# A change to a kernel

A Trainium2 kernel in raw Bass. Each change is traced through the code before it is run; then its result is given, and at the end why.

## The reference

~~~python
import numpy as np
import jax
import jax.numpy as jnp
def _softmax(x, axis=-1):
    return jax.nn.softmax(x, axis=axis)
def _gelu(x):
    return jax.nn.gelu(x, approximate=True)
def _silu(x):
    return jax.nn.silu(x)
def _sigmoid(x):
    return jax.nn.sigmoid(x)
def _layernorm(x, axis=-1, eps=1e-05):
    m = jnp.mean(x, axis=axis, keepdims=True)
    v = jnp.var(x, axis=axis, keepdims=True)
    return (x - m) / jnp.sqrt(v + eps)
def _scatter_add(tgt, idx, src, axis=0):
    return tgt.at[idx].add(src)
def _segment_sum(src, seg, n):
    return jax.ops.segment_sum(src, seg, n)
kernel_name = 'mk_gnn_preln_d1_gnn_r8_11b4d7'
def setup_inputs(seed: int=0):
    np.random.seed(seed)
    _w = jnp.asarray
    def _rec_inputs():
        import jax
        import jax.numpy as jnp
        _gk = jax.random.key(seed)
        x = -0.0003713 + 1 * jax.random.normal(jax.random.fold_in(_gk, 1), (12500, 128), jnp.float32)
        src = jax.random.randint(jax.random.fold_in(_gk, 2), (200000,), 0, 12500, jnp.int32)
        dst = jax.random.randint(jax.random.fold_in(_gk, 3), (200000,), 0, 12500, jnp.int32)
        _o = jnp.argsort(dst, stable=True)
        src = src[_o]
        dst = dst[_o]
        return (x, src, dst)
    x, src, dst = _rec_inputs()
    def _L0_gnn_setup():
        import jax, jax.numpy as jnp
        import numpy as np
        N_NODES, N_EDGES, D_FEAT = (12500, 62500, 128)
        key = jax.random.key(seed)
        k1, k2, k3, k4 = jax.random.split(key, 4)
        feat = jax.random.normal(k1, (N_NODES, D_FEAT), dtype=jnp.float32)
        W = jax.random.normal(k2, (D_FEAT, 2 * D_FEAT), dtype=jnp.float32) * 0.05
        b = jnp.zeros((D_FEAT,), dtype=jnp.float32)
        src = jax.random.randint(k3, (N_EDGES,), 0, N_NODES)
        dst = jax.random.randint(k4, (N_EDGES,), 0, N_NODES)
        return {'feat': feat, 'W': W, 'b': b, 'src': src, 'dst': dst}
    _L0_gnn_all = _L0_gnn_setup()
    _L0_gnn_in = {k: v for k, v in _L0_gnn_all.items() if k in ('W', 'b')}
    del _L0_gnn_all
    return {'x': x, 'src': src, 'dst': dst, 'L0_gnn_W': _L0_gnn_in['W'], 'L0_gnn_b': _L0_gnn_in['b']}
def reference(x, src, dst, L0_gnn_W, L0_gnn_b):
    import jax
    import jax.numpy as jnp
    def _L0_gnn_ref(feat, W, b, src, dst):
        import jax, jax.numpy as jnp
        import numpy as np
        N_NODES, N_EDGES, D_FEAT = (12500, 62500, 128)
        N = feat.shape[0]
        degs = jax.ops.segment_sum(jnp.ones(dst.shape, dtype=feat.dtype), dst, num_segments=N)
        norm = jnp.maximum(degs, 1.0) ** (-0.5)
        edge_in = jnp.concatenate([feat[dst], feat[src]], axis=-1)
        msg = edge_in @ W.T + b
        msg = (norm[src] * norm[dst])[:, None] * msg
        return jax.ops.segment_sum(msg, dst, num_segments=N)
    h = jnp.maximum(_layernorm(x, axis=-1), 0.0)
    x = x + _L0_gnn_ref(h, L0_gnn_W, L0_gnn_b, src, dst)
    return x
_drawn_inputs = setup_inputs
def setup_inputs(seed=0):
    import zlib
    import numpy as np
    out = dict(_drawn_inputs(seed))
    spreads = {'L0_gnn_b': (0.0, 0.1)}
    factors = {}
    for name, (base, spread) in spreads.items():
        noise = np.random.default_rng([zlib.crc32(name.encode()), seed]).standard_normal(out[name].shape)
        drawn = base * np.exp(spread * noise) if base else spread * noise
        out[name] = jnp.asarray(drawn.astype(out[name].dtype))
    for name, factor in factors.items():
        out[name] = (out[name] * factor).astype(out[name].dtype)
    return out
~~~

## The kernel

This version passes the check below. Parts that the changes do not touch are left out, as marked.

~~~python
import concourse.bass as bass
from concourse import mybir
from contextlib import ExitStack
def gnn_layer(nc, x, src, dst, W, b, out):
    f32, bf16, i32 = mybir.dt.float32, mybir.dt.bfloat16, mybir.dt.int32
    ALU = mybir.AluOpType
    ACT = mybir.ActivationFunctionType
    AX = mybir.AxisListType
    N, D = x.shape
    E = src.shape[0]
    P = 128
    TILES = -(-N // P)
    LAST_ROWS = N - (TILES - 1) * P
    SPC = 16
    STEP_E = SPC * P
    STEPS = -(-E // STEP_E)
    CH = STEPS * SPC
    REAL_CH = -(-E // P)
    LAST_CH = REAL_CH - (STEPS - 1) * SPC
    FULL_ROWS = E // STEP_E
    LIST_LOADS = 48 if FULL_ROWS >= 16 else 32
    TAIL_E = E - FULL_ROWS * STEP_E
    NPC = N * P // E
    GC = 8
    GROUPS = CH // GC
    WIN = P
    BACK = (WIN - NPC) // 2
    GW = WIN + NPC * (GC - 1)
    PAD = P // 2
    COLS = TILES * P + 2 * PAD
    ROW = D + 4
    EPS = 1e-5
    FAR = -32768.0
    BATCHES = 7
    PASSES = 7
    CUTS = [0] + [TILES // PASSES * (i + 1) - 1 for i in range(PASSES - 1)] + [TILES]
    ORDER = [6, 5, 0, 1, 2, 3, 4]
    EARLY = [6, 5]
    STAT_GROUPS = [(CUTS[5], CUTS[7]), (CUTS[0], CUTS[2]), (CUTS[2], CUTS[4]), (CUTS[4], CUTS[5])]
    DB, DA = 16, 12
    CB = 4
    PC = CH // PASSES
    PW = (PC // GC - 1) * 4 + DA
    HOT_PASSES = [(0, 2), (2, 4), (4, 6), (6, 7)]
    HPC = 2 * PC
    Q = COLS // DB
    ES = 6 if STEPS > 40 else 1
    EC, EG = ES * SPC, ES * SPC // GC
    ET = -(-((EG - 1) * NPC * GC - BACK + GW) // P)
    LATE = ES + EG + 2
    assert ET == ES + 1 and LATE + ET < STEPS - 1
    BOUNDS = [ES, ES + 1, ES + 2, ES + 3] + ([ES + EG - 1, ES + EG] if ES > 1 else []) + [ES + EG + 1, LATE, LATE + ET, STEPS - 1, STEPS]
    BOUNDS = sorted(set(BOUNDS))
    TQ = P // DB
    assert D == P and NPC == 8 and STEPS == TILES and TILES % PASSES == 0 and CH == PASSES * PC
    assert E % P == P // 2 and PAD % DB == 0
    assert PAD + TILES * P <= COLS and (GROUPS - 1) * NPC * GC + PAD - BACK + GW <= COLS
    row_of = lambda a, t, k: a[t * P:(t + k) * P, :].rearrange("(t p) d -> p t d", p=P)
    table = nc.dram_tensor("table", (TILES * P, ROW), f32, kind="Internal").ap()
    ctx = ExitStack()
    with ctx:
        sb = lambda name, shape, dt: ctx.enter_context(nc.sbuf_tensor(name, shape, dt))
        sem = lambda name: ctx.enter_context(nc.semaphore(name))
        banks = [ctx.enter_context(nc.psum_tensor(f"bank{i}", [P, 512], f32)) for i in range(8)]
        AG = sb("AG", [P, max(COLS, TILES * ROW)], f32)
        SR = sb("SR", [P, COLS], f32)
        EX = sb("EX", [P, EC * ROW], f32)
        xrows = AG[:, 0:TILES * ROW].rearrange("p (t r) -> p t r", r=ROW)
        xall, H = xrows[:, :, 0:D], xrows
        ER = EX[:, :].rearrange("p (j r) -> p j r", r=ROW)
        SP_ROW = 96
        GO = sb("GO", [P, SPC * (ROW + WIN)], f32)
        raw0 = EC * ROW - 3 * STEP_E
        FREE = raw0 // ROW
        src_raw, src_f, digits_raw = (EX[0:STEPS, raw0 + i * STEP_E:raw0 + (i + 1) * STEP_E] for i in range(3))
        dst_raw, dst_f = (GO[0:STEPS, i * STEP_E:(i + 1) * STEP_E] for i in range(2))
        dst_raw, src_raw = dst_raw.bitcast(i32), src_raw.bitcast(i32)
        b_raw = digits_raw[:, 0:STEP_E // 2].bitcast(bf16)
# ... lines 79 to 87 left out
        ident = sb("ident", [P, P], f32)
        w_in = sb("w_in", [P, 2 * D], f32)
        wT = sb("wT", [P, 2 * D], f32)
        brow = sb("brow", [1, D + 1], f32)
# ... lines 92 to 108 left out
        pick = sb("pick", [64, 2 * P - DB], f32)
        step_node = sb("step_node", [P, STEPS], f32)
        chunk_node = sb("chunk_node", [P, SPC], f32)
        row_i = sb("row_i", [64, 1], i32)
        counting = sb("counting", [P, Q + PW * (CB + 1)], f32)
        cnt = counting[0:64, 0:Q]
        part = counting[0:64, Q:Q + PW]
        own = counting[0:64, Q + PW:Q + PW * (CB + 1)].rearrange("p (q c) -> p q c", c=CB)
        deg_sb = sb("deg_sb", [P, P], f32)
        deg = sb("deg", [P, TILES], f32)
        root = sb("root", [P, TILES], f32)
        norm = sb("norm", [P, TILES], f32)
        idx = sb("idx", [P, SPC], i32)
        G = GO[:, 0:SPC * ROW].rearrange("p (j r) -> p j r", r=ROW)
        OH = GO[:, SPC * ROW:SPC * (ROW + WIN)].rearrange("p (j n) -> p j n", n=WIN)
        waste = GO[:, 0:CH // 2].bitcast(bf16)
        h_st = sb("h_st", [P, ROW], f32)
        x_st = sb("x_st", [P, D], f32)
        a_st = sb("a_st", [P, P], f32)
        s_st = sb("s_st", [1, P], f32)
        hT = sb("hT", [P, P], f32)
        t1 = sb("t1", [P, D], f32)
        o_st = sb("o_st", [P, D], f32)
        grel = sb("grel", [P, GC], f32)
        early_raw, early_f = a_st[0:EC, :].bitcast(i32), hT[0:EC, :]
        early_idx = sb("early_idx", [P, EC], i32)
        tile_i = x_st[:, 0:EC].bitcast(i32)
        tile_f = deg_sb[:, 0:EC]
        wide = first[:, 0:GC * P]
        at_place = wide.bitcast(f32)
        early_oh = counting[:, 0:GC * WIN].rearrange("p (j n) -> p j n", n=WIN)
        found = stats[:, :, :].rearrange("p t k -> p (t k)")[:, 0:GC // 2 * TILES].rearrange("p (j t) -> p j t", t=TILES)
        e_stats = sb("e_stats", [P, GC, 6], f32)
        e_mean2, e_dif, e_var, e_std, e_rstd, e_norm, e_scl, e_off = (
            sb(f"e_{name}", [P, GC], f32) for name in ("mean2", "dif", "var", "std", "rstd", "norm", "scl", "off"))
        scr = SR[:, :]
        digit_b = scr[:, 0:CH // 2].bitcast(bf16)
        digit_a = scr[:, CH // 2:CH].bitcast(bf16)
        hot_b = scr[:, CH:CH + DB * HPC // 2].bitcast(bf16).rearrange("p (m v c) -> p m v c", m=HPC // CB, c=CB)
        o0 = CH + DB * HPC // 2
        hot_a = scr[:, o0:o0 + DA * HPC // 2].bitcast(bf16).rearrange("p (m v c) -> p m v c", m=HPC // CB, c=CB)
        o0 += DA * HPC // 2
        b_i, a_i = (scr[0:STEPS, o0 + i * STEP_E:o0 + (i + 1) * STEP_E].bitcast(i32) for i in range(2))
        n_i, lo_i, hi_i = (scr[:, i * CH:(i + 1) * CH].bitcast(i32) for i in range(3))
        lo_f, hi_f = (scr[:, i * CH:(i + 1) * CH] for i in range(3, 5))
# ... lines 154 to 168 left out
        src_float = sem("src_float")
        w_turned = sem("w_turned")
        w_ready = sem("w_ready")
        dst_turned = sem("dst_turned")
# ... lines 173 to 224 left out
        e_hot = sem("e_hot")
        e_used = sem("e_used")
        e_added = sem("e_added")
        consts_float = sem("consts_float")
        root_ready = sem("root_ready")
        var_ready = sem("var_ready")
        std_ready = sem("std_ready")
        ln_ready = sem("ln_ready")
        table_done = sem("table_done")
        sums_clear = sem("sums_clear")
        idx_ready = sem("idx_ready")
        waited = sem("waited")
        landed = [sem(f"landed{i}") for i in range(SPC)]
        hot = sem("hot")
        chunk_used = sem("chunk_used")
        group_added = sem("group_added")
        h_loaded = sem("h_loaded")
        x_loaded = sem("x_loaded")
        h_turned = sem("h_turned")
        hT_ready = sem("hT_ready")
        staged = sem("staged")
        fin_mm = sem("fin_mm")
        t1_done = sem("t1_done")
        out_ready = sem("out_ready")
        stored = sem("stored")
        SUM_A, SUM_B, SUM_E, LOOK, TURN, SELF, FIN, NODES = banks
        agg_ps = [SUM_A, SUM_B, SUM_E]
        s_ps = [bank[:, 256:512] for bank in agg_ps]
        def wait_prior(eng, what, value):
            if not (isinstance(value, int) and value == 0):
                eng.wait_ge(what, value)
        def walk(eng, step):
            for a, b in zip(BOUNDS, BOUNDS[1:]):
                if b - a == 1:
                    step(a, a)
                else:
                    with eng.Fori(a, b) as i:
                        step(i, a)
        look_group = lambda i, a: i - ES if a < ES + EG else None
        sum_group = lambda i, a: i - ES - 1 if ES < a <= ES + EG else None
        add_group = lambda i, a: i - ES - 2 if ES + 2 <= a < LATE else None
        done_tile = lambda i, a: i - 2 if a - 2 >= ET else None
        late_tile = lambda i, a: i - LATE if LATE <= a < LATE + ET else None
        def order(i, a):
            if a < LATE:
                return i - 2 - ET
            return LATE - 2 - ET + 2 * (i - LATE) if a < LATE + ET else i - 2
        def next_order(i, a):
            return order(i, a) + (2 if late_tile(i, a) is not None else 1)
        def rows_of(t):
            return LAST_ROWS if isinstance(t, int) and t == TILES - 1 else P
        def flag_value(eng):
            eng.wait_ge(flag_ready, 1)
            return eng.value_load(flag_i[0:1, 0:1], min_val=0, max_val=1)
        block = ctx.enter_context(nc.Block())
        @block.sync
        def _(sp):
            def load_list(raw, lst, list_in, pads):
                k = FULL_ROWS // 16 * 16
                if k:
                    sp.dma_start(raw[0:k, :], lst[0:k * STEP_E].rearrange("(s e) -> s e", e=STEP_E)).then_inc(list_in, 16)
                sp.wait_ge(edge_pads, pads)
                sp.dma_start(raw[k:FULL_ROWS, :], lst[k * STEP_E:FULL_ROWS * STEP_E].rearrange("(s e) -> s e", e=STEP_E)).then_inc(list_in, 16)
                sp.dma_start(raw[FULL_ROWS:STEPS, 0:TAIL_E], lst[FULL_ROWS * STEP_E:E].rearrange("(s e) -> s e", s=1)).then_inc(list_in, 16)
            sp.dma_start(early_raw, src[0:EC * P].rearrange("(c e) -> c e", e=P)).then_inc(early_in, 16)
            load_list(dst_raw, dst, dst_in, 1)
            for i in ORDER:
                t0, t1 = CUTS[i], min(CUTS[i + 1], TILES - 1)
                sp.dma_start(xall[:, t0:t1, :], row_of(x, t0, t1 - t0)).then_inc(x_in[i], 16)
                if t1 == TILES - 1:
                    sp.wait_ge(consts, 2)
                    sp.dma_start(xall[0:LAST_ROWS, TILES - 1, :], x[(TILES - 1) * P:N, :]).then_inc(x_in[i], 16)
                if i == 6:
                    load_list(src_raw, src, src_in, 2)
            sp.dma_start(w_in[:, :], W).then_inc(w_loaded, 16)
            sp.dma_start(brow[0:1, 0:D], b.rearrange("(a d) -> a d", a=1)).then_inc(w_loaded, 16)
            for i, rows, n in ((0, act_rows, 1), (1, act_rows, 2), (2, act_rows, 3), (3, act_rows, 4),
                               (5, dve_rows, 1), (4, act_rows, 5), (6, dve_rows, 2)):
                sp.wait_ge(rows, n)
                sp.dma_start(row_of(table, CUTS[i], CUTS[i + 1] - CUTS[i]), H[:, CUTS[i]:CUTS[i + 1], :]).then_inc(table_done, 16)
            sp.wait_ge(table_done, 16 * BATCHES)
            quick = flag_value(sp)
            with sp.If(quick == 0):
                sp.dma_start(xall[:, 0:TILES - 1, :], row_of(x, 0, TILES - 1)).then_inc(x_again, 16)
                sp.dma_start(xall[0:LAST_ROWS, TILES - 1, :], x[(TILES - 1) * P:N, :]).then_inc(x_again, 16)
                sp.wait_ge(all_rows, 1)
                sp.dma_start(row_of(table, 0, TILES), H).then_inc(table_again, 16)
                sp.wait_ge(table_again, 16)
            def load_rows(t, n):
                r = rows_of(t)
                wait_prior(sp, h_turned, n)
                sp.dma_start(h_st[0:r, :], table[bass.ds(t * P, r), :]).then_inc(h_loaded, 16)
                wait_prior(sp, t1_done, n)
                sp.dma_start(x_st[0:r, :], x[bass.ds(t * P, r), :]).then_inc(x_loaded, 16)
            def store_rows(t, n):
                r = rows_of(t)
                sp.wait_ge(out_ready, n + 1)
                sp.dma_start(out[bass.ds(t * P, r), :], o_st[0:r, :]).then_inc(stored, 16)
            def step(i, a):
                t, late = done_tile(i, a), late_tile(i, a)
                if t is None:
                    return
                n = order(i, a)
                if late is not None:
                    load_rows(late, n + 1)
                    store_rows(t, n)
                    load_rows(i - 1, n + 2)
                    store_rows(late, n + 1)
                else:
                    load_rows(i - 1, n + 1)
                    store_rows(t, n)
            with sp.If(quick == 1):
                load_rows(ET, 0)
                walk(sp, step)
                load_rows(TILES - 1, TILES - 1)
                store_rows(TILES - 2, TILES - 2)
                store_rows(TILES - 1, TILES - 1)
            with sp.Else():
# ... lines 343 to 348 left out
                store_rows(TILES - 1, TILES - 1)
            sp.wait_ge(stored, 16 * TILES)
        @block.gpsimd
        def _(pool):
# ... lines 353 to 363 left out
            for c in range(EC):
# ... lines 365 to 368 left out
                pool.indirect_dma_start(ER[:, c, 0:D], None, x[:, :],
                                        bass.IndirectOffsetOnAxis(ap=early_idx[:, c:c + 1], axis=0)).then_inc(early_landed, 16)
            quick = flag_value(pool)
            pool.wait_ge(table_done, 16 * BATCHES)
            def gather(j):
                pool.indirect_dma_start(G[:, j, :], None, table[:, :],
                                        bass.IndirectOffsetOnAxis(ap=idx[:, j:j + 1], axis=0)).then_inc(landed[j], 16)
            with pool.If(quick == 1):
                def step(i, a):
                    for j in range(LAST_CH if a == STEPS - 1 else SPC):
                        if j % GC == 0:
                            pool.wait_ge(idx_ready, 2 * (i - ES) + j // GC + 1)
                            pool.sem_inc(waited)
                        if a > ES and j % 4 == 0:
                            pool.wait_ge(chunk_used, (i - ES - 1) * SPC + j + 4)
                            pool.sem_inc(waited)
                        gather(j)
# ... lines 386 to 399 left out
        def _(act):
# ... lines 401 to 406 left out
            for half in range(2):
                h = slice(half * STEP_E // 2, (half + 1) * STEP_E // 2)
                last = nc.scalar.activation(a_raw[:, h], a_i[:, h], ACT.Identity, bias=a_first[0:STEPS, half:half + 1])
            last.then_inc(digits_float, 1)
            for k in range(4):
# ... lines 412 to 420 left out
            def deviations(g):
                s = slice(*STAT_GROUPS[g])
                act.wait_ge(var_ready, g + 1)
                nc.scalar.activation(std[:, s], var[:, s], ACT.Sqrt).then_inc(std_ready, 1)
            def roots(i, n):
                s = slice(CUTS[i], CUTS[i + n])
                act.wait_ge(deg_ready, i + n)
                nc.scalar.activation(root[:, s], deg[:, s], ACT.Sqrt).then_inc(root_ready, 1)
            def normalize(i, scale, offset, ready):
                for t in range(CUTS[i], CUTS[i + 1]):
                    last = nc.scalar.activation(H[:, t, 0:D], xall[:, t, :], ACT.Relu,
                                                scale=scale[:, t:t + 1], bias=offset[:, t:t + 1])
                last.then_inc(ready, 1)
            deviations(0)
            for k in range(4):
                act.wait_ge(src_turned, k + 1)
                last = nc.scalar.copy(
                    srci[:, :].rearrange("p (s j) -> p j s", j=SPC)[:, 4 * k:4 * k + 4, :],
                    banks[k][:, 0:4 * STEPS].rearrange("p (j s) -> p j s", j=4))
            last.then_inc(src_ready, 1)
            act.wait_ge(rel_ready, 1)
# ... lines 442 to 459 left out
            normalize(3, scl, off, act_rows)
            act.wait_ge(w_turned, 1)
            nc.scalar.copy(wT[:, :], banks[6][:, 0:2 * D]).then_inc(w_ready, 1)
            roots(4, 2)
# ... lines 464 to 468 left out
            def hand_idx(i, half):
                nc.scalar.copy(idx[:, half * GC:(half + 1) * GC],
                               srci[:, bass.ds(i * SPC + half * GC, GC)]).then_inc(idx_ready, 1)
            def turned_h(t, n):
                r = rows_of(t)
                act.wait_ge(h_turned, n + 1)
                nc.scalar.copy(hT[:, 0:r], TURN[:, 0:r]).then_inc(hT_ready, 1)
            def stage(t, n, adds, added=group_added):
                act.wait_ge(added, adds)
                wait_prior(act, fin_mm, n)
                nc.scalar.copy(a_st[:, :], AG[:, bass.ds(t * P + PAD, P)])
                nc.scalar.copy(s_st[:, :], SR[SP_ROW:SP_ROW + 1, bass.ds(t * P + PAD, P)]).then_inc(staged, 1)
            with act.If(quick == 1):
                def load_wide(e):
                    act.dma_start(wide, src[bass.ds(e * GC * P, GC * P)].rearrange("(o e) -> o e", o=1)
                                  .broadcast_to([P, GC * P])).then_inc(wide_in, 16)
                def early_rows(e):
                    act.wait_ge(e_scl_ready, e + 1)
                    wait_prior(act, e_used, GC * e)
                    nc.scalar.copy(ER[:, 0:GC, D:D + 1].rearrange("p j o -> p (j o)"), e_norm[:, :])
                    for j in range(GC):
                        last = nc.scalar.activation(ER[:, j, 0:D], ER[:, bass.ds(GC * e + j, 1), 0:D].rearrange("p o d -> p (o d)"),
                                                    ACT.Relu, scale=e_scl[:, j:j + 1], bias=e_off[:, j:j + 1])
                    last.then_inc(e_rows, 1)
                def step(i, a):
                    e, late, ahead = look_group(i, a), late_tile(i, a), a < STEPS - 1
                    if done_tile(i, a) is not None:
                        turned_h(i - 2, order(i, a))
                    if late is not None:
                        turned_h(late, order(i, a) + 1)
                        stage(late, order(i, a) + 1, EG, e_added)
                    if sum_group(i, a) is not None:
                        early_rows(sum_group(i, a))
                    if ahead:
                        act.wait_ge(chunk_used, (i - ES) * SPC + GC)
                        hand_idx(i + 1, 0)
                    if e is not None:
                        act.wait_ge(e_var_ready, e + 1)
                        nc.scalar.activation(e_std[:, :], e_var[:, :], ACT.Sqrt).then_inc(e_std_ready, 1)
                    if a - 1 >= ET:
                        stage(i - 1, next_order(i, a), 2 * i + 1 - EG)
                    if ahead:
                        act.wait_ge(chunk_used, (i - ES + 1) * SPC)
                        hand_idx(i + 1, 1)
                    if a + 1 < ES + EG and e is not None:
                        act.wait_ge(looked_up, 2 * (e + 1))
                        load_wide(e + 1)
                load_wide(0)
                hand_idx(ES, 0)
                hand_idx(ES, 1)
                walk(act, step)
                turned_h(TILES - 2, TILES - 2)
                stage(TILES - 1, TILES - 1, GROUPS - EG)
                turned_h(TILES - 1, TILES - 1)
            with act.Else():
                act.wait_ge(all_norm, 1)
                nc.scalar.activation(root[:, :], deg[:, :], ACT.Sqrt).then_inc(all_norm, 1)
                act.wait_ge(all_scaled, 1)
                act.wait_ge(table_done, 16 * BATCHES)
                act.wait_ge(x_again, 32)
                with act.Fori(0, TILES) as t:
                    nc.scalar.activation(H[:, bass.ds(t, 1), 0:D].rearrange("p o d -> p (o d)"),
                                         xall[:, bass.ds(t, 1), :].rearrange("p o d -> p (o d)"), ACT.Relu,
                                         scale=scl[:, bass.ds(t, 1)], bias=off[:, bass.ds(t, 1)]).then_inc(tile_again, 1)
                act.wait_ge(tile_again, TILES)
                act.sem_inc(all_rows)
                with act.Fori(0, GROUPS) as g:
                    act.wait_ge(all_summed, g * TILES + 1)
                    nc.scalar.copy(idx[:, 0:GC], srci[:, bass.ds(g * GC, GC)]).then_inc(idx_ready, 1)
                stage(0, 0, GROUPS * TILES + 1, all_added)
                turned_h(0, 0)
                with act.Fori(1, TILES - 1) as t:
                    stage(t, t, GROUPS * TILES + 1, all_added)
                    turned_h(t, t)
                stage(TILES - 1, TILES - 1, GROUPS * TILES + 1, all_added)
                turned_h(TILES - 1, TILES - 1)
        @block.vector
        def _(dve):
            count = [0]
            def link(ins):
                count[0] += 1
                ins.then_inc(dve_step, 1)
                dve.wait_ge(dve_step, count[0])
            V = nc.vector
            tail = slice(FULL_ROWS // 32 * 32, STEPS)
            V.memset(dst_raw[tail, TAIL_E:STEP_E], N - 1).then_inc(edge_pads, 1)
            V.memset(src_raw[tail, TAIL_E:STEP_E], 0).then_inc(edge_pads, 1)
# ... lines 556 to 566 left out
            def statistics(i):
                dve.wait_ge(x_in[i], 16 if i < BATCHES - 1 else 32)
                for t in range(CUTS[i], CUTS[i + 1]):
                    last = V.bn_stats(stats[:, t, :], xall[:, t, :])
                return last
            def variances(i):
                s = slice(*STAT_GROUPS[i])
                V.tensor_tensor(mean2[:, s], stats[:, s, 1], stats[:, s, 4], ALU.add)
                V.tensor_tensor(dif[:, s], stats[:, s, 1], stats[:, s, 4], ALU.subtract)
                link(V.tensor_tensor(var[:, s], stats[:, s, 2], stats[:, s, 5], ALU.add))
                V.tensor_scalar(var[:, s], var[:, s], 1.0 / D, EPS, ALU.mult, ALU.add)
                link(V.scalar_tensor_tensor(out=dif[:, s], in0=dif[:, s], scalar=0.25, in1=dif[:, s],
                                            op0=ALU.mult, op1=ALU.mult))
                V.tensor_tensor(var[:, s], var[:, s], dif[:, s], ALU.add).then_inc(var_ready, 1)
            def scales(i):
                s = slice(*STAT_GROUPS[i])
                dve.wait_ge(std_ready, i + 1)
                link(V.reciprocal(rstd[:, s], std[:, s]))
                V.scalar_tensor_tensor(out=nmr[:, s], in0=mean2[:, s], scalar=-0.5, in1=rstd[:, s],
                                       op0=ALU.mult, op1=ALU.mult).then_inc(ln_ready, 1)
            def hot_digits(n):
                p0, p1 = HOT_PASSES[n]
                if n:
                    dve.wait_ge(counted, p0)
                cs = slice(p0 * PC, p1 * PC)
                m = (p1 - p0) * PC // CB
                for v in range(DB):
                    V.tensor_single_scalar(hot_b[:, 0:m, v, :], digit_b[:, cs].rearrange("p (m c) -> p m c", c=CB), float(v), ALU.is_equal)
                for v in range(DA):
                    last = V.tensor_single_scalar(hot_a[:, 0:m, v, :], digit_a[:, cs].rearrange("p (m c) -> p m c", c=CB), float(v), ALU.is_equal)
                last.then_inc(hot_ready, 1)
            def cut_pass(i):
                q0 = i * (PC // GC) * 4
                dve.wait_ge(counted, i + 1)
                link(V.tensor_tensor(own[:, :, :], banks[4 + i % 2][0:64, 0:PW * CB].rearrange("p (q c) -> p q c", c=CB),
                                     diag[:, :].unsqueeze(1).broadcast_to([64, PW, CB]), ALU.mult))
                link(V.tensor_reduce(part[:, :], own[:, :, :], AX.X, ALU.add))
                if i:
                    dve.wait_ge(cnt_added, i)
                V.tensor_tensor(cnt[:, q0:q0 + PW], cnt[:, q0:q0 + PW], part[:, :], ALU.add).then_inc(cnt_added, 1)
            def degrees(i):
                dve.wait_ge(deg_turned, i + 1)
                s = slice(CUTS[i], CUTS[i + 1])
                V.tensor_single_scalar(deg[:, s], banks[7][:, s], 1.0, ALU.max).then_inc(deg_ready, 1)
            def norms(i, n, count, rows=True):
                s = slice(CUTS[i], CUTS[i + n])
                dve.wait_ge(root_ready, count)
                link(V.reciprocal(norm[:, s], root[:, s]))
                if rows:
                    V.tensor_tensor(scl[:, s], rstd[:, s], norm[:, s], ALU.mult)
                    V.tensor_tensor(off[:, s], nmr[:, s], norm[:, s], ALU.mult)
                V.tensor_copy(H[:, s, D:ROW], norm[:, s].unsqueeze(2).broadcast_to([P, CUTS[i + n] - CUTS[i], ROW - D])
                              ).then_inc(scale_ready, 1)
            def scale_rows(i, n):
                s = slice(CUTS[i], CUTS[i + 1])
                dve.wait_ge(pre_ready, n)
                V.tensor_tensor(H[:, s, 0:D], H[:, s, 0:D], norm[:, s].unsqueeze(2).broadcast_to([P, CUTS[i + 1] - CUTS[i], D]),
                                ALU.mult).then_inc(dve_rows, 1)
# ... lines 625 to 638 left out
            link(V.tensor_tensor(first[:, :].rearrange("p (s j) -> p s j", j=SPC),
                                 step_node[:, :].unsqueeze(2).broadcast_to([P, STEPS, SPC]),
                                 chunk_node[:, :].unsqueeze(1).broadcast_to([P, STEPS, SPC]), ALU.add))
            rel_v = rel[:, :].rearrange("p (s j) -> p j s", j=SPC)
            first_v = first[:, :].rearrange("p (s j) -> p j s", j=SPC)
            for k in range(4):
                dve.wait_ge(dst_turned, k + 1)
                last = V.tensor_tensor(rel_v[:, 4 * k:4 * k + 4, :],
                                       banks[4 + k][:, 0:4 * STEPS].rearrange("p (j s) -> p j s", j=4),
                                       first_v[:, 4 * k:4 * k + 4, :], ALU.subtract)
            last.then_inc(rel_ready, 1)
# ... lines 650 to 700 left out
            with dve.If(quick == 0):
# ... lines 702 to 710 left out
                with dve.Fori(0, GROUPS) as g:
                    dve.wait_ge(all_counted, g + 1)
                    for j in range(GC):
                        V.tensor_scalar(hot_lo[:, j, :], nodes[:, :], lo_f[:, bass.ds(g * GC + j, 1)], None, ALU.is_equal)
                        last = V.tensor_scalar(hot_hi[:, j, :], nodes[:, :], hi_f[:, bass.ds(g * GC + j, 1)], None, ALU.is_equal)
                    last.then_inc(all_hot_ready, 1)
                dve.wait_ge(all_counted, GROUPS + 1)
                V.tensor_copy(deg_sb[0:TILES, :], banks[4][0:TILES, 0:P]).then_inc(rows_counted, 1)
                dve.wait_ge(deg_turned, PASSES + 1)
                V.tensor_single_scalar(deg[:, :], banks[7][:, 0:TILES], 1.0, ALU.max).then_inc(all_norm, 1)
                dve.wait_ge(all_norm, 2)
                V.reciprocal(norm[:, :], root[:, :]).then_inc(all_norm, 1)
                dve.wait_ge(all_norm, 3)
                dve.wait_ge(table_done, 16 * BATCHES)
                V.tensor_tensor(scl[:, :], rstd[:, :], norm[:, :], ALU.mult)
                V.tensor_tensor(off[:, :], nmr[:, :], norm[:, :], ALU.mult)
                V.tensor_copy(H[:, :, D:ROW], norm[:, :].unsqueeze(2).broadcast_to([P, TILES, ROW - D])).then_inc(all_scaled, 1)
            V.tensor_copy(NODES[:, 0:WIN], nodes[:, :]).then_inc(bank_nodes, 1)
            dve.wait_ge(bank_nodes, 1)
            def finish(t, n):
                r = rows_of(t)
                dve.wait_ge(fin_mm, n + 1)
                dve.wait_ge(x_loaded, 16 * (n + 1))
                V.scalar_tensor_tensor(out=t1[0:r, :], in0=SELF[0:r, 0:D], scalar=FIN[0:r, D:D + 1], in1=x_st[0:r, :],
                                       op0=ALU.mult, op1=ALU.add).then_inc(t1_done, 1)
                dve.wait_ge(t1_done, n + 1)
                wait_prior(dve, stored, 16 * n)
                V.scalar_tensor_tensor(out=o_st[0:r, :], in0=FIN[0:r, 0:D], scalar=norm[0:r, bass.ds(t, 1)],
                                       in1=t1[0:r, :], op0=ALU.mult, op1=ALU.add).then_inc(out_ready, 1)
            with dve.If(quick == 1):
                clear = EG * NPC * GC + PAD - BACK + GW - NPC * GC
                dve.wait_ge(table_done, 16 * BATCHES)
                V.memset(AG[:, 0:clear], 0.0)
                V.memset(SR[SP_ROW:SP_ROW + 1, 0:clear], 0.0).then_inc(sums_clear, 1)
                dve.wait_ge(sums_clear, 1)
                def hots(i, half, k, prior):
                    for j in range(half * GC, half * GC + k):
                        if prior and j % 4 == 0:
                            dve.wait_ge(chunk_used, (i - ES - 1) * SPC + j + 4)
                        V.tensor_scalar(OH[:, j, :], NODES[:, 0:WIN], rel[:, bass.ds(i * SPC + j, 1)], None,
                                        ALU.is_equal).then_inc(hot, 1)
                def add(g, half, k=GC, prior=True):
                    w = WIN + NPC * (k - 1)
                    at = g * (NPC * GC) + PAD - BACK
                    dve.wait_ge(chunk_used, (g - EG) * GC + k)
                    if prior:
                        dve.wait_ge(group_added, g - EG)
                    old = min(GW - NPC * GC, w)
                    for sums, ps in ((AG[:, :], agg_ps[half][:, :]),
                                     (SR[SP_ROW:SP_ROW + 1, :], s_ps[half][SP_ROW:SP_ROW + 1, :])):
                        last = V.tensor_tensor(sums[:, bass.ds(at, old)], sums[:, bass.ds(at, old)], ps[:, 0:old], ALU.add)
                        if w > old:
                            last = V.tensor_copy(sums[:, bass.ds(at + old, w - old)], ps[:, old:w])
                    last.then_inc(group_added, 1)
                LINKS = 7
                def mine(ins, e, c):
                    ins.then_inc(early_step, 1)
                    dve.wait_ge(early_step, e * LINKS + c)
                def early_places(e):
                    dve.wait_ge(wide_in, 16 * (e + 1))
                    mine(V.tensor_single_scalar(wide, wide, P - 1, ALU.bitwise_and), e, 1)
                    V.tensor_scalar(at_place, wide, place[:, 0:1], None, ALU.is_equal).then_inc(place_ready, 1)
                def early_variances(e):
                    for j in range(GC):
                        last = V.bn_stats(e_stats[:, j, :], ER[:, bass.ds(GC * e + j, 1), 0:D].rearrange("p o d -> p (o d)"))
                    mine(last, e, 2)
                    V.tensor_tensor(e_mean2[:, :], e_stats[:, :, 1], e_stats[:, :, 4], ALU.add)
                    V.tensor_tensor(e_dif[:, :], e_stats[:, :, 1], e_stats[:, :, 4], ALU.subtract)
                    mine(V.tensor_tensor(e_var[:, :], e_stats[:, :, 2], e_stats[:, :, 5], ALU.add), e, 3)
                    V.tensor_scalar(e_var[:, :], e_var[:, :], 1.0 / D, EPS, ALU.mult, ALU.add)
                    mine(V.scalar_tensor_tensor(out=e_dif[:, :], in0=e_dif[:, :], scalar=0.25, in1=e_dif[:, :],
                                                op0=ALU.mult, op1=ALU.mult), e, 4)
                    V.tensor_tensor(e_var[:, :], e_var[:, :], e_dif[:, :], ALU.add).then_inc(e_var_ready, 1)
                def early_norms(e, half):
                    dve.wait_ge(looked_up, 2 * e + half + 1)
                    for j in range(GC // 2):
                        last = V.scalar_tensor_tensor(out=found[:, j, :], in0=nodes[:, 0:TILES],
                                                      scalar=tile_f[:, bass.ds(GC * e + half * (GC // 2) + j, 1)],
                                                      in1=LOOK[:, j * TILES:(j + 1) * TILES], op0=ALU.is_equal, op1=ALU.mult)
                    last.then_inc(picked, 1)
                    dve.wait_ge(picked, 2 * e + half + 1)
                    if half == 0:
                        wait_prior(dve, e_rows, e)
                    mine(V.tensor_reduce(e_norm[:, half * (GC // 2):(half + 1) * (GC // 2)], found[:, :, :], AX.X, ALU.add),
                         e, 5 + half)
                def early_scales(e):
                    dve.wait_ge(e_std_ready, e + 1)
                    mine(V.reciprocal(e_rstd[:, :], e_std[:, :]), e, 7)
                    V.tensor_tensor(e_scl[:, :], e_rstd[:, :], e_norm[:, :], ALU.mult).then_inc(e_scaled, 1)
                    dve.wait_ge(e_scaled, e + 1)
                    V.scalar_tensor_tensor(out=e_off[:, :], in0=e_mean2[:, :], scalar=-0.5, in1=e_scl[:, :],
                                           op0=ALU.mult, op1=ALU.mult).then_inc(e_scl_ready, 1)
                def early_hots(e):
                    wait_prior(dve, e_used, GC * e)
                    V.tensor_tensor(early_oh[:, :, :], NODES[:, 0:WIN].unsqueeze(1).broadcast_to([P, GC, WIN]),
                                    rel[:, bass.ds(GC * e, GC)].unsqueeze(2).broadcast_to([P, GC, WIN]),
                                    ALU.is_equal).then_inc(e_hot, 1)
                def early_add(e):
                    at = e * (NPC * GC) + PAD - BACK
                    dve.wait_ge(e_used, GC * (e + 1))
                    dve.wait_ge(group_added, 2)
                    wait_prior(dve, e_added, e)
                    V.tensor_tensor(AG[:, bass.ds(at, GW)], AG[:, bass.ds(at, GW)], SUM_E[:, 0:GW], ALU.add)
                    V.tensor_tensor(SR[SP_ROW:SP_ROW + 1, bass.ds(at, GW)], SR[SP_ROW:SP_ROW + 1, bass.ds(at, GW)],
                                    s_ps[2][SP_ROW:SP_ROW + 1, 0:GW], ALU.add).then_inc(e_added, 1)
                def step(i, a):
                    k, prior = LAST_CH if a == STEPS - 1 else SPC, a > ES
                    e, late = look_group(i, a), late_tile(i, a)
                    hots(i, 0, min(k, GC), prior)
                    if prior:
                        add(2 * i - 1, 1, GC, True)
                    if add_group(i, a) is not None:
                        early_add(add_group(i, a))
                    if sum_group(i, a) is not None:
                        early_hots(sum_group(i, a))
                    if e is not None:
                        early_places(e)
                        if a == ES:
                            dve.wait_ge(early_landed, 16 * EC)
                        early_variances(e)
                    hots(i, 1, k - GC, prior)
                    if done_tile(i, a) is not None:
                        finish(i - 2, order(i, a))
                    if e is not None:
                        early_norms(e, 0)
                    if late is not None:
                        finish(late, order(i, a) + 1)
                    add(2 * i, 0, GC, prior)
                    if e is not None:
                        early_norms(e, 1)
                        early_scales(e)
# ... lines 842 to 874 left out
        def _(pe):
            T = nc.tensor
# ... lines 877 to 895 left out
            def count_passes(n):
                pe.wait_ge(hot_ready, n + 1)
                for i in range(*HOT_PASSES[n]):
                    m0 = (i - HOT_PASSES[n][0]) * PC // CB
                    for m in range(PC // CB):
                        q0 = (m * CB // GC) * 4
                        last = T.matmul(banks[4 + i % 2][0:64, q0 * CB:(q0 + DA) * CB],
                                        hot_b[:, m0 + m].rearrange("p v c -> p (v c)"),
                                        hot_a[:, m0 + m].rearrange("p v c -> p (v c)"),
                                        start=(m == 0), stop=(m == PC // CB - 1), skip_group_check=True)
                    last.then_inc(counted, 1)
            def turn_counts(i):
                t0, t1 = CUTS[i], CUTS[i + 1]
                pe.wait_ge(cnt_added, i + 1)
                if i:
                    pe.wait_ge(deg_ready, i)
                for a in range(TQ):
                    q0 = PAD // DB + t0 * TQ + a
                    last = T.matmul(banks[7][:, t0:t1], pick[:, P - DB - DB * a:2 * P - DB - DB * a],
                                    cnt[:, q0:q0 + (t1 - t0 - 1) * TQ + 1:TQ],
                                    start=(a == 0), stop=(a == TQ - 1), skip_group_check=True)
                last.then_inc(deg_turned, 1)
            pe.wait_ge(digits_ready, 1)
            pe.wait_ge(src_float, 1)
            for k in range(SPC):
                last = T.transpose(banks[k // 4][:, (k % 4) * STEPS:(k % 4 + 1) * STEPS],
                                   src_f[:, k * P:(k + 1) * P], ident[0:STEPS, 0:STEPS])
                if k % 4 == 3:
                    last.then_inc(src_turned, 1)
# ... lines 925 to 937 left out
            for k in range(2):
                last = T.transpose(banks[6][:, k * D:(k + 1) * D], w_in[:, k * D:(k + 1) * D], ident[:, :])
            last.then_inc(w_turned, 1)
            count_passes(3)
            turn_counts(6)
            quick = flag_value(pe)
            with pe.If(quick == 0):
                pe.sem_inc(all_counted)
                def count_group(g, start):
                    pe.wait_ge(all_hot_ready, g + 1)
                    for j in range(GC):
                        last = T.matmul(banks[4][:, 0:P], hot_hi[:, j, :], hot_lo[:, j, :],
                                        start=start and j == 0, stop=False, skip_group_check=True)
                    last.then_inc(all_counted, 1)
                count_group(0, True)
# ... lines 953 to 955 left out
                T.transpose(banks[7][:, 0:TILES], deg_sb[0:TILES, :], ident[0:TILES, 0:TILES]).then_inc(deg_turned, 1)
            def turn_tile(t, n):
                r = rows_of(t)
                pe.wait_ge(h_loaded, 16 * (n + 1))
                T.transpose(TURN[:, 0:r], h_st[0:r, 0:D], ident[0:r, 0:r]).then_inc(h_turned, 1)
            def finish_tile(t, n):
                r = rows_of(t)
                pe.wait_ge(hT_ready, n + 1)
                pe.wait_ge(staged, n + 1)
                wait_prior(pe, out_ready, n)
                T.matmul(SELF[0:r, 0:D], hT[:, 0:r], wT[:, 0:D], start=True, stop=True)
                T.matmul(FIN[0:r, 0:D + 1], s_st[0:1, 0:r], brow[0:1, :], start=True, stop=False, skip_group_check=True)
                T.matmul(FIN[0:r, 0:D], a_st[:, 0:r], wT[:, D:2 * D], start=False, stop=True,
                         skip_group_check=True).then_inc(fin_mm, 1)
            def sum_chunk(agg, s_out, j, start, stop, rows=G, onehot=OH):
                T.matmul(agg, rows[:, j, 0:D], onehot[:, j, :], start=start, stop=stop, skip_group_check=True)
                return T.matmul(s_out, rows[:, j, D - SP_ROW:D + 1], onehot[:, j, :], start=False, stop=stop, skip_group_check=True)
            pe.wait_ge(w_ready, 1)
            with pe.If(quick == 1):
                def look_up(e, half):
                    pe.wait_ge(place_ready, e + 1)
                    wait_prior(pe, picked, 2 * e + half)
                    for j in range(GC // 2):
                        c = half * (GC // 2) + j
                        last = T.matmul(LOOK[:, j * TILES:(j + 1) * TILES], at_place[:, c * P:(c + 1) * P], norm[:, :],
                                        start=(j == 0), stop=(j == GC // 2 - 1), skip_group_check=True)
                    last.then_inc(looked_up, 1)
                def early_sum(e, jj):
                    if jj == 0:
                        pe.wait_ge(e_rows, e + 1)
                        pe.wait_ge(e_hot, e + 1)
                        wait_prior(pe, e_added, e)
                    c0 = NPC * jj
                    sum_chunk(SUM_E[:, c0:c0 + WIN], s_ps[2][0:SP_ROW + 1, c0:c0 + WIN], jj, jj == 0, jj == GC - 1,
                              ER, early_oh).then_inc(e_used, 1)
                def step(i, a):
                    k = LAST_CH if a == STEPS - 1 else SPC
                    late, n = late_tile(i, a), order(i, a)
                    for j in range(k):
                        half, jj = j // GC, j % GC
                        if jj == 0 and a > ES:
                            pe.wait_ge(group_added, 2 * (i - ES) - 1 + half)
                        pe.wait_ge(landed[j], 16 * (i - ES + 1))
                        pe.wait_ge(hot, (i - ES) * SPC + j + 1)
                        c0 = NPC * jj
                        stop = jj == GC - 1 or j == k - 1
                        last = sum_chunk(agg_ps[half][:, c0:c0 + WIN],
                                         s_ps[half][0:SP_ROW + 1, c0:c0 + WIN], j, jj == 0, stop)
                        last.then_inc(chunk_used, 1)
                        if j == 0 and done_tile(i, a) is not None:
                            turn_tile(i - 2, n)
                        if j == 3 and done_tile(i, a) is not None:
                            finish_tile(i - 2, n)
                        if late is not None and j == 4:
                            turn_tile(late, n + 1)
                        if late is not None and j == 6:
                            finish_tile(late, n + 1)
                        if look_group(i, a) is not None and j in (5, 11):
                            look_up(look_group(i, a), j // GC)
                        if sum_group(i, a) is not None and j >= GC:
                            early_sum(sum_group(i, a), jj)
                walk(pe, step)
                for t in (TILES - 2, TILES - 1):
                    turn_tile(t, t)
                    finish_tile(t, t)
            with pe.Else():
                pe.sem_inc(all_summed)
                with pe.Fori(0, GROUPS) as g:
                    for j in range(GC):
                        pe.wait_ge(landed[j], 16 * (g + 1))
                    pe.sem_inc(waited)
                    with pe.Fori(0, TILES) as w:
                        visit = g * TILES + w
                        pe.wait_ge(all_added, visit + 1)
                        pe.wait_ge(all_hot, visit + 2)
                        for j in range(GC):
                            last = sum_chunk(SUM_A[:, 0:P], s_ps[0][0:SP_ROW + 1, 0:P], j, j == 0, j == GC - 1)
                        last.then_inc(all_summed, 1)
                turn_tile(0, 0)
                finish_tile(0, 0)
                with pe.Fori(1, TILES - 1) as t:
                    turn_tile(t, t)
                    finish_tile(t, t)
                turn_tile(TILES - 1, TILES - 1)
                finish_tile(TILES - 1, TILES - 1)
def kernel(x, src, dst, L0_gnn_W, L0_gnn_b):
    import numpy as np
# ... lines 1043 to 1046 left out
    for name, a in (("x", x), ("src", src), ("dst", dst), ("W", L0_gnn_W), ("b", L0_gnn_b)):
        a = np.ascontiguousarray(a)
        arrays[f"in_{name}"] = a
        args.append(nc.dram_tensor(f"in_{name}", a.shape, mybir.dt.from_np(a.dtype), kind="ExternalInput").ap())
    out = nc.dram_tensor("out_nodes", args[0].shape, mybir.dt.float32, kind="ExternalOutput").ap()
    gnn_layer(nc, *args, out)
    r = run_bass_kernel_spmd(nc, [arrays], core_ids=[0])
    return r.results[0]["out_nodes"]
~~~

## The check

Each version is built for the chip and then run in the instruction-level simulator with its race detector on. The run must end, and the outputs must be finite and agree with the reference within bounds. A version can fail by a data race, a semaphore race, a deadlock, NaN or inf, wrong values, a read of memory that it has not written, or a refusal by the build. The simulator fills memory that was never written with NaN and refuses most reads of bytes that still belong to an earlier tile.

## Change 1, to the kernel above

~~~diff
--- before.py
+++ after.py
@@ -130,6 +130,7 @@
         t1 = sb("t1", [P, D], f32)
         o_st = sb("o_st", [P, D], f32)
         grel = sb("grel", [P, GC], f32)
+        x_last, o_last = w_in[:, 0:D], w_in[:, D:2 * D]
         early_raw, early_f = a_st[0:EC, :].bitcast(i32), hT[0:EC, :]
         early_idx = sb("early_idx", [P, EC], i32)
         tile_i = x_st[:, 0:EC].bitcast(i32)
@@ -271,8 +272,9 @@
             return LATE - 2 - ET + 2 * (i - LATE) if a < LATE + ET else i - 2
         def next_order(i, a):
             return order(i, a) + (2 if late_tile(i, a) is not None else 1)
+        is_last = lambda t: isinstance(t, int) and t == TILES - 1
         def rows_of(t):
-            return LAST_ROWS if isinstance(t, int) and t == TILES - 1 else P
+            return LAST_ROWS if is_last(t) else P
         def flag_value(eng):
             eng.wait_ge(flag_ready, 1)
             return eng.value_load(flag_i[0:1, 0:1], min_val=0, max_val=1)
@@ -314,12 +316,15 @@
                 r = rows_of(t)
                 wait_prior(sp, h_turned, n)
                 sp.dma_start(h_st[0:r, :], table[bass.ds(t * P, r), :]).then_inc(h_loaded, 16)
-                wait_prior(sp, t1_done, n)
-                sp.dma_start(x_st[0:r, :], x[bass.ds(t * P, r), :]).then_inc(x_loaded, 16)
+                if is_last(t):
+                    sp.wait_ge(w_turned, 1)
+                else:
+                    wait_prior(sp, t1_done, n)
+                sp.dma_start((x_last if is_last(t) else x_st)[0:r, :], x[bass.ds(t * P, r), :]).then_inc(x_loaded, 16)
             def store_rows(t, n):
                 r = rows_of(t)
                 sp.wait_ge(out_ready, n + 1)
-                sp.dma_start(out[bass.ds(t * P, r), :], o_st[0:r, :]).then_inc(stored, 16)
+                sp.dma_start(out[bass.ds(t * P, r), :], (o_last if is_last(t) else o_st)[0:r, :]).then_inc(stored, 16)
             def step(i, a):
                 t, late = done_tile(i, a), late_tile(i, a)
                 if t is None:
@@ -505,6 +510,8 @@
                     if e is not None:
                         act.wait_ge(e_var_ready, e + 1)
                         nc.scalar.activation(e_std[:, :], e_var[:, :], ACT.Sqrt).then_inc(e_std_ready, 1)
+                    if a == STEPS - 1:
+                        turned_h(TILES - 2, TILES - 2)
                     if a - 1 >= ET:
                         stage(i - 1, next_order(i, a), 2 * i + 1 - EG)
                     if ahead:
@@ -517,9 +524,8 @@
                 hand_idx(ES, 0)
                 hand_idx(ES, 1)
                 walk(act, step)
-                turned_h(TILES - 2, TILES - 2)
+                turned_h(TILES - 1, TILES - 1)
                 stage(TILES - 1, TILES - 1, GROUPS - EG)
-                turned_h(TILES - 1, TILES - 1)
             with act.Else():
                 act.wait_ge(all_norm, 1)
                 nc.scalar.activation(root[:, :], deg[:, :], ACT.Sqrt).then_inc(all_norm, 1)
@@ -729,13 +735,15 @@
             dve.wait_ge(bank_nodes, 1)
             def finish(t, n):
                 r = rows_of(t)
+                x_t, o_t = (x_last, o_last) if is_last(t) else (x_st, o_st)
                 dve.wait_ge(fin_mm, n + 1)
                 dve.wait_ge(x_loaded, 16 * (n + 1))
-                V.scalar_tensor_tensor(out=t1[0:r, :], in0=SELF[0:r, 0:D], scalar=FIN[0:r, D:D + 1], in1=x_st[0:r, :],
+                V.scalar_tensor_tensor(out=t1[0:r, :], in0=SELF[0:r, 0:D], scalar=FIN[0:r, D:D + 1], in1=x_t[0:r, :],
                                        op0=ALU.mult, op1=ALU.add).then_inc(t1_done, 1)
                 dve.wait_ge(t1_done, n + 1)
-                wait_prior(dve, stored, 16 * n)
-                V.scalar_tensor_tensor(out=o_st[0:r, :], in0=FIN[0:r, 0:D], scalar=norm[0:r, bass.ds(t, 1)],
+                if not is_last(t):
+                    wait_prior(dve, stored, 16 * n)
+                V.scalar_tensor_tensor(out=o_t[0:r, :], in0=FIN[0:r, 0:D], scalar=norm[0:r, bass.ds(t, 1)],
                                        in1=t1[0:r, :], op0=ALU.mult, op1=ALU.add).then_inc(out_ready, 1)
             with dve.If(quick == 1):
                 clear = EG * NPC * GC + PAD - BACK + GW - NPC * GC
@@ -1010,14 +1018,16 @@
                             turn_tile(late, n + 1)
                         if late is not None and j == 6:
                             finish_tile(late, n + 1)
+                        if a == STEPS - 1 and j == k - 2:
+                            turn_tile(TILES - 2, TILES - 2)
                         if look_group(i, a) is not None and j in (5, 11):
                             look_up(look_group(i, a), j // GC)
                         if sum_group(i, a) is not None and j >= GC:
                             early_sum(sum_group(i, a), jj)
                 walk(pe, step)
-                for t in (TILES - 2, TILES - 1):
-                    turn_tile(t, t)
-                    finish_tile(t, t)
+                finish_tile(TILES - 2, TILES - 2)
+                turn_tile(TILES - 1, TILES - 1)
+                finish_tile(TILES - 1, TILES - 1)
             with pe.Else():
                 pe.sem_inc(all_summed)
                 with pe.Fori(0, GROUPS) as g:
~~~

### Trace

1. The diff, hunk by hunk.
 - Names `x_last, o_last`: the two column halves of `w_in`, [128,128] f32 each.
 - `is_last(t)`; `rows_of` rewritten with it.
 - SP `load_rows`: for the last tile the wait is `w_turned >= 1` instead of `t1_done >= n`, and the destination is `x_last`. `store_rows` reads `o_last` there.
 - ACT: `turned_h(96,96)` moves inside the last step, before `stage`; after the walk, `turned_h(97,97)` precedes `stage(97,...)`.
 - DVE `finish`: `x_last`/`o_last` for tile 97, with no `stored` wait there.
 - PE: `turn_tile(96,96)` moves into the last step at j == k-2; the tail keeps finish 96, turn 97, finish 97.

2. Numbers. N=12500 gives TILES=98 and LAST_ROWS=12500-97*128=84. E=200000 gives STEPS=98, REAL_CH=1563 and LAST_CH=1563-1552=11. ES=6, EC=96, EG=12, GROUPS=196. ET=ceil(828/128)=7, LATE=20. BOUNDS ends 27, 97, 98, so steps 27..96 form a loop and i=a=97 is static. There k=11, so the new turn falls at j=9.

3. Does `x_last` land on weights still in use? The printed readers of `w_in` are the two transposes into `banks[6]`, the second with `then_inc(w_turned, 1)`. The Trainium skill on TensorE says that matmuls complete in program order, so `sp.wait_ge(w_turned, 1)` covers both reads. The load into `w_in` must itself have landed before the transposes; that PE wait is in lines left out. Columns D:2D are written by DVE for `o_last` after `dve.wait_ge(x_loaded, 16 * 98)`, which follows the SP wait. Both halves are free by then.

4. Is the store consistent? `finish(97)` writes `o_last[0:84, :]` under `out_ready` 98, and `store_rows(97,97)` waits for 98 and reads the same 84 rows. `o_last` has no earlier store, so omitting the `stored` wait leaves no overwrite. Stores 96 and 97 may be in flight together, but the only later wait is `sp.wait_ge(stored, 16 * TILES)`, the full total. That wait needs every increment of both.

5. Does the PE move deadlock? In step 97: turn 95 at j=0, finish 95 at j=3, turn 96 at j=9, the last needing `h_loaded >= 16*97`. SP issues `load_rows(96,96)` in its step 97 after `h_turned >= 96`, which turn 95 gives. SP does not need finish 95 for the h load. For finish 95, tile 95 was staged in ACT's step 96 and turned by `turned_h(95,95)` early in step 97. DVE's `finish(95)` follows `hots(97,1,3)` and has what it needs. PE therefore reaches j=9.

6. ACT in step 97: `turned_h(96,96)` waits `h_turned >= 97`, given at j=9; then `stage(96,96,183)` waits for 183 additions and `fin_mm >= 96`. `add(194)` needs `chunk_used >= 182*8+8 = 1464`, reached at j=7 of step 97. PE's finish 96 then has `hT_ready` 97, `staged` 97 and `out_ready` 96. No cycle appears.

7. Is `hT` overwritten while finish 95 reads it? Formerly the copy followed `stage` with its `fin_mm` wait. Now `turned_h(96)` waits on the transpose issued after finish 95 on PE, and PE completion order closes that. TURN is free too: finish 95 waited `hT_ready >= 96`, after ACT read the bank. After the walk, turn 97 follows finish 96, and `turned_h(97)` waits for it. `stage(97)` waits `fin_mm >= 97` before rewriting `a_st` and `s_st`. Closed.

8. Do `t1`, FIN and SELF survive tile 97? PE's finish 97 waits `out_ready >= 97`, meaning DVE's second op for tile 96 has read `t1` and FIN. DVE's first op for 97 waits `fin_mm >= 98`. The new operands begin at partition 0 in SBUF, fp32, with unchanged widths. Legal and ordered.

9. The removed `t1_done` wait also counted loads. Before, x load n was issued after `t1_done >= n`, and DVE gives that only after `x_loaded >= 16*n`. Thus one x load at a time used `x_loaded`. Now SP issues:
 - step 97: x of tile 96 into `x_st`, taking `x_loaded` from 1536 toward 1552;
 - `store_rows(95,95)`: waits `out_ready >= 96`;
 - `load_rows(97,97)`: waits `h_turned >= 97`, issues h, waits `w_turned >= 1` (met long ago), then issues x into `x_last` with another 16 on `x_loaded`.

10. Does any of these waits imply that tile 96's x load landed? `out_ready` 96 belongs to tile 95, whose x was counted at 1536. `h_turned` 97 comes from turn 96, which waits on `h_loaded` 97 only. `w_turned` belongs to the weights. The h load of tile 96 was issued before its x load, on the same queue, and says nothing about x. DVE's `finish(96)`, which waits for x 96, comes after `fin_mm` 97, and SP no longer waits for it.

11. Consequence: `dve.wait_ge(x_loaded, 16 * 97)` in `finish(96)` asks for 1552 while both x loads may be posting. For instance, 10 increments of load 96 and 6 of load 97 reach 1552 with part of `x_st` stale. The Trainium skill on DMA states this case: two DMAs in flight sharing a semaphore can satisfy the earlier wait early, and the issuing queue is not FIFO in completion. In the printed code `h_loaded` stays serial through `h_turned`, so this fault is confined to `x_loaded`. The long gap before j=9 usually hides it in time, but no edge orders it.

12. The quick==0 branch has SP lines left out; the verdict does not need them. Weighing: reuse of `w_in`, the moved turns and the missing `stored` wait all close, and values on a typical schedule would be right. What remains is the `x_loaded` wait of tile 96, which increments of two unordered loads can meet. The race detector is expected to report it as a semaphore race; a stale read of `x_st` is the data side of the same fault.

Verdict before the run: it fails with a semaphore race (chance of passing: 16 in 100).

### Result

The version failed with a semaphore race.

~~~text
SemaphoreRace: DVE (I-3946) waits for semaphore $206 x_loaded >= 1552, which can be met by SP (I-256) (incremented it to 1552) and also by SP (I-262) (incremented it to 1568): on hardware the wait may pass after either.
~~~

## Trying a fix

Steps 9 to 11 of the trace name this fault: the DVE wait for 1552 is `finish(96)`, I-256 is tile 96's x load and I-262 tile 97's. A repair must keep the load into `x_last` out of the counter that tile 96 waits on; a semaphore of its own does so and retains the early load.

~~~diff
--- before.py
+++ after.py
@@ -242,4 +242,5 @@
         h_loaded = sem("h_loaded")
         x_loaded = sem("x_loaded")
+        x_last_loaded = sem("x_last_loaded")
         h_turned = sem("h_turned")
         hT_ready = sem("hT_ready")
@@ -321,5 +322,6 @@
                 else:
                     wait_prior(sp, t1_done, n)
-                sp.dma_start((x_last if is_last(t) else x_st)[0:r, :], x[bass.ds(t * P, r), :]).then_inc(x_loaded, 16)
+                sp.dma_start((x_last if is_last(t) else x_st)[0:r, :], x[bass.ds(t * P, r), :]).then_inc(
+                    x_last_loaded if is_last(t) else x_loaded, 16)
             def store_rows(t, n):
                 r = rows_of(t)
@@ -738,5 +740,8 @@
                 x_t, o_t = (x_last, o_last) if is_last(t) else (x_st, o_st)
                 dve.wait_ge(fin_mm, n + 1)
-                dve.wait_ge(x_loaded, 16 * (n + 1))
+                if is_last(t):
+                    dve.wait_ge(x_last_loaded, 16)
+                else:
+                    dve.wait_ge(x_loaded, 16 * (n + 1))
                 V.scalar_tensor_tensor(out=t1[0:r, :], in0=SELF[0:r, 0:D], scalar=FIN[0:r, D:D + 1], in1=x_t[0:r, :],
                                        op0=ALU.mult, op1=ALU.add).then_inc(t1_done, 1)
~~~

`x_loaded` now ends at 1552 with tile 96, each of its loads still held behind the previous `t1_done`, and tile 97 alone raises `x_last_loaded` to 16. DVE still orders its write of `o_last` after SP's `w_turned` wait. The remaining risks are one more semaphore, a left-out line that counts `x_loaded` to 1568, and a second fault among the moved turns. `stored` is waited for at its full total, so two stores in flight are harmless. A pass is likely. Chance of passing: 88 in 100.

The patched version passed the check.

The run confirms that the race is gone and no second fault shows; the patched version was not run on a chip. The patch cures the fault and gives up nothing of the change: both x loads may still overlap. The forecast's "each of its loads still held behind the previous `t1_done`" is false for the first: in `load_rows(ET, 0)`, `wait_prior` skips a value of 0. The "must" before the patch is too strict: an SP wait for `x_loaded >= 16 * 97` before the last x load would also make the count unambiguous, at the price of the overlap of the two x loads. Any use of `x_loaded` in the left-out lines remains unseen, and no other printed place needs mending.

## Why change 1 failed

The deciding rule is from the Trainium skill on DMA: when two DMAs in flight share a semaphore, a wait for the first one's count can pass early, since engines post separately. Before the change, `t1_done >= 97`, given only after `x_loaded >= 1552`, held back the last load. By the skill's engine-count rule, its 84 rows use 14 engines, so the sequencer posts 2 increments at once. A chip could give wrong rows (not run).

The trace in hindsight. The forecast before the run was right, by the right cause. Steps 9 and 10 decided it, and they hold. Step 11's "usually hides it in time" is a guess: tile 96's x load is issued only after the first operation of `finish(95)`, and no timing is shown. Step 3 leaned on the left-out PE wait for `w_in`, and step 12 set aside the left-out SP lines. The patched version keeps the `w_in` reuse, the moved turns and the missing `stored` wait, so those closures hold in the simulator.

To carry over. When a change gives one DMA its own buffer and drops the wait that kept loads one at a time, check whether that wait also kept their shared completion semaphore unambiguous. With a separate buffer but a shared count, the later load can still help to meet the earlier wait, unless its increments are ordered after that wait or after the earlier load's completion.
